# A change to a kernel

A Trainium2 kernel in raw Bass. Each change is traced through the code before it is run; then its result is given, and at the end why.

## The inputs

From the reference program:

~~~python
kernel_name = 'mk_gps_d1_gnn_r32_a7fd4b'
~~~

The reference program's inputs, by name, type and shape:

~~~text
x: float32 [10000, 512]
src: int32 [10000]
dst: int32 [10000]
L0_gnn_label: int32 [1]
L0_gnn_W1_l: float32 [512, 512]
L0_gnn_W1_r: float32 [512, 512]
L0_gnn_b1: float32 [512]
L0_gnn_W2_l: float32 [512, 512]
L0_gnn_W2_r: float32 [512, 512]
L0_gnn_b2: float32 [512]
L0_mix_w_qkv: float32 [512, 1536]
L0_mix_proj_mat: float32 [8, 64, 64]
L0_mix_w_proj: float32 [512, 512]
L0_mix_b_proj: float32 [512]
L0_ffn_Wr: float32 [512, 8]
L0_ffn_br: float32 [8]
L0_ffn_W1: float32 [8, 512, 64]
L0_ffn_b1: float32 [8, 64]
L0_ffn_W2: float32 [8, 64, 512]
L0_ffn_b2: float32 [8, 512]
~~~

## The kernel

This version passes the check below. Parts that the changes do not touch are left out, as marked.

~~~python
from contextlib import ExitStack
import concourse.bass as bass
from concourse import mybir
P = 128
D = 512
KC = D // P
TG = 4
GROUP = TG * P
N = 10000
NG = 4 * -(-N // (4 * GROUP))
NP = NG * GROUP
NT = NG * TG
PAIRS = NG // 2
TRASH = NP - P
HEADS, HD = 8, 64
EXP, EH = 8, 64
SLOTS = 21
EDGE_FROM, EDGE_EXTRA = 8, 10
AW = 520
LOW = 32
STACK = LOW + EXP
EPS = 1e-5
ALU = mybir.AluOpType
ACT = mybir.ActivationFunctionType
F32 = mybir.dt.float32
F32R = mybir.dt.float32r
I32 = mybir.dt.int32
U32 = mybir.dt.uint32
def need(eng, sem, value):
    if not (isinstance(value, int) and value <= 0):
        eng.wait_ge(sem, value)
def active(t, lag, count):
    return not isinstance(t, int) or 0 <= t - lag < count
def turns(eng, body, tail, head=1, last=0, skip=0):
    for k in range(skip, 8 * head):
        body(k // 8, k % 8)
    with eng.Fori(head, PAIRS - last) as it:
        for k in range(8):
            body(it, k)
    for k in range(8 * last):
        body(PAIRS - last + k // 8, k % 8)
    for k in range(tail):
        body(PAIRS, k)
def group_turns(eng, body, tail, head=1, last=0):
    for b in range(2 * head):
        body(b // 2, b % 2)
    with eng.Fori(head, PAIRS - last) as it:
        for b in range(2):
            body(it, b)
    for b in range(2 * last):
        body(PAIRS - last + b // 2, b % 2)
    for b in range(tail):
        body(PAIRS + b // 2, b % 2)
def quad_turns(eng, body, tail, last=0):
    for k in range(4):
        body(0, k)
    with eng.Fori(1, NG // 4 - last) as it:
        for k in range(4):
            body(it, k)
    for k in range(4 * last):
        body(NG // 4 - last + k // 4, k % 4)
    for k in range(tail):
        body(NG // 4, k)
def lagged(turn, k, lag, per=8):
    return turn + (k - lag) // per, (k - lag) % per
def build(nc, x, src, dst, w1lT, w1rT, b1, w2lT, w2rT, b2, wqT, wkT, wv, pmat, wproj, bproj,
          wr, br, f1, fb1, f2, fb2, ident_in, tri_in, bmask_in, hmask_in, trash_in, expand_in,
          iota_in, out):
    with ExitStack() as ctx:
        def sb(name, shape, dt=F32):
            return ctx.enter_context(nc.sbuf_tensor(name, shape, dt))
        def sem(name):
            return ctx.enter_context(nc.semaphore(name))
        def split_d(name, shape):
            return [nc.dram_tensor(f"{name}_{n}_d", shape, F32) for n in ("high", "low")]
        hT_d = split_d("hT", [NG, P, KC * GROUP])
        w1l_d, w2r_d, f1_d, f2_d = (split_d(w, [P, KC * D]) for w in ("w1l", "w2r", "f1", "f2"))
        q_d = nc.dram_tensor("q_d", [NG, P, KC * GROUP], F32)
        r_d = nc.dram_tensor("r_d", [NG, P, KC * GROUP], F32)
        agg1_d = nc.dram_tensor("agg1_d", [NP, AW], F32)
        agg2_d = nc.dram_tensor("agg2_d", [NP, D], F32)
        y_d = nc.dram_tensor("y_d", [NP, D], F32)
        part_d = nc.dram_tensor("part_d", [NG, P, TG * D], F32)
        agg1_g = agg1_d.ap().rearrange("(g p j) w -> g p (j w)", p=P, j=TG)
        agg2_g = agg2_d.ap().rearrange("(g p j) w -> g p (j w)", p=P, j=TG)
        y_g = y_d.ap().rearrange("(g p j) w -> g p (j w)", p=P, j=TG)
        x_g = x.rearrange("(g p j) w -> g p (j w)", p=P, j=TG)
# ... lines 88 to 91 left out
        bank = [ctx.enter_context(nc.psum_tensor(f"bank{i}", [P, D], F32)) for i in range(8)]
# ... lines 93 to 102 left out
        KS = sb("KS", [P, KC, STACK])
# ... lines 104 to 107 left out
        def at(name, first, count=1, dt=F32, shape=None):
            return nc.alloc_sbuf_tensor_at(name, shape or [P, count, TG, D], dt,
                                           offset=base + int(first * TG * D * 4))
        def halves(name, first, count=1):
            return [at(f"{name}_high", first, count, F32R), at(f"{name}_low", first + count, count, F32R)]
# ... lines 113 to 117 left out
        E = at("head_expand", 9.5, dt=F32R, shape=[P, KC, P])
# ... lines 119 to 142 left out
        def router(name, place, cols, dt=F32):
            return nc.alloc_sbuf_tensor_at(name, [P, TG, cols], dt,
                                           offset=base + (19 * TG * D + 2 * D + 128 + place * TG * EXP) * 4)
# ... lines 146 to 155 left out
        G = sb("G", [P, 4, D])
        G_low = nc.alloc_sbuf_tensor_at("G_low", [P, 4, D], F32R, offset=nc.sbuf_base - 4 * D * 4)
        S = sb("S", [P, 4, P], F32R)
# ... lines 159 to 162 left out
        O = sb("O", [P, 4, AW])
# ... lines 164 to 173 left out
        def pair(name):
            return [sem(f"{name}{b}") for b in range(2)]
# ... lines 176 to 230 left out
        def prepared(eng):
            eng.drain().then_inc(s_prep, 1)
            eng.wait_ge(s_prep, 5)
        def need_apart(eng, sem, value):
            need(eng, sem, value)
            if not isinstance(value, int):
                eng.sem_inc(s_past[eng.engine], 1)
        def flat(buf, b=0):
            return buf[:, b].rearrange("p c n -> p (c n)").bitcast(F32)
        def chunks(psum):
            return psum[:, :].rearrange("p (c n) -> p c n", c=KC)
        def low_half(eng, out_, full, high):
            return eng.tensor_tensor(out_, full, high.bitcast(F32), ALU.subtract)
        def kpn(w):
            return w.rearrange("(c p) n -> p c n", p=P)
        LAG = ({"gather": 2, "stats": 4, "norm": 5, "build": 5, "high": 5, "sum": 6, "scatter": 7},
               {"gather": 0, "build": 2, "high": 2, "sum": 3, "scatter": 4})
        mix_edges, done = [], 0
        for t in range(32):
            now = 0 if t < EDGE_FROM else 1 + (t % 2 if EDGE_EXTRA <= t < 32 else 0)
            mix_edges.append([(s // 8, s % 8) for s in range(done, done + now)])
            done += now
        ahead = done - 32
        def edge_steps(turn, k):
            t = 8 * turn + k
            if isinstance(t, int) and t < 32:
                return mix_edges[t]
            return [lagged(turn, k, -ahead)] if active(t, -ahead, NT + 5) else []
        def item(ph, turn, k, what):
            lag = LAG[ph][what]
            t = 8 * turn + k
            if not active(t, lag, NT):
                return None
            turn_l, kk = lagged(turn, k, lag)
            return t - lag, turn_l, kk // 4, kk % 4
        def edge_load(sp, ph, turn, b):
            g = 2 * turn + b
            need(sp, e_s, ph * NT + 4 * g - 4)
            need(sp, e_gl, ph * NT + 4 * g - 4)
            for to, of in ((esrc[:, b, :], src_g[g]), (edst[:, b, :], dst_g[g]),
                           (erow[:, b, :], dst_row[g].to_broadcast([P, GROUP]))):
                sp.dma_start(to, of).then_inc(e_in[b], 16)
        def gather(pool, ph, i, turn, b, j, table):
            if j == 0:
                need_apart(pool, e_in[b], 48 * (ph * PAIRS + turn + 1))
            need_apart(pool, e_mm, ph * NT + i - 3)
            pool.indirect_dma_start(G[:, j, :], None, table,
                                    bass.IndirectOffsetOnAxis(ap=esrc[:, b, j:j + 1], axis=0)
                                    ).then_inc(e_g[j], 16)
        def edge_gather(pool, ph, turn, k, table, skip=0):
            it = item(ph, turn, k, "gather")
            if it and not (isinstance(it[0], int) and it[0] < skip):
                gather(pool, ph, *it, table)
        def edge_scatter(pool, ph, turn, k, agg, width):
            it = item(ph, turn, k, "scatter")
            if it:
                i, _, _, j = it
                if ph == 0 and isinstance(i, int) and i == 0:
                    pool.wait_ge(s_z1, 16 * NG)
                need_apart(pool, e_o, ph * NT + i + 1)
                need_apart(pool, e_sc, 16 * (ph * NT + i))
                pool.indirect_dma_start(agg, bass.IndirectOffsetOnAxis(ap=eidx[:, j, 0:1], axis=0),
                                        O[:, j, 0:width], None, compute_op=ALU.add).then_inc(e_sc, 16)
# ... lines 294 to 319 left out
        def edge_pe(pe, ph, turn, k, psum):
            it = item(ph, turn, k, "sum")
            if it:
                i, _, _, j = it
                pe.wait_ge(e_s, ph * NT + i + 1)
                need(pe, e_o, ph * NT + i)
                pe.wait_ge(e_gl, ph * NT + i + 1)
                pe.matmul(psum, S[:, j, :], G_high[:, j % 2, :], start=True, stop=False)
                pe.matmul(psum, S[:, j, :], G_low[:, j, :], start=False, stop=True).then_inc(e_mm, 1)
        def edge_out(act, ph, turn, k, psum):
            it = item(ph, turn, k, "sum")
            if it:
                i, _, _, j = it
                act.wait_ge(e_mm, ph * NT + i + 1)
                need(act, e_sc, 16 * (ph * NT + i - 3))
                act.copy(O[:, j, 0:D], psum).then_inc(e_o, 1)
        def edge_high(act, ph, turn, k):
            it = item(ph, turn, k, "high")
            if it:
                i, turn1, b, j = it
                if ph == 0:
                    act.wait_ge(e_n, i + 1)
                else:
                    act.wait_ge(e_g[j], 16 * (NT // 4 + 2 * turn1 + b + 1))
                need(act, e_mm, ph * NT + i - 1)
                act.copy(G_high[:, j % 2, :], G[:, j, :]).then_inc(e_gh, 1)
        def edge_low(pool, ph, turn, k):
            it = item(ph, turn, k, "high")
            if it:
                i, _, _, j = it
                pool.wait_ge(e_gh, ph * NT + i + 1)
                low_half(pool, G_low[:, j, :], G[:, j, :], G_high[:, j % 2, :]).then_inc(e_gl, 1)
# ... lines 352 to 363 left out
        def _(sp):
# ... lines 365 to 386 left out
            def nodes(turn, k):
# ... lines 388 to 416 left out
                if isinstance(t, int) and t == NT - 2:
                    sp.wait_ge(a_tr, NT - TG)
                    sp.wait_ge(a_xl, NT - TG)
                    sp.dma_start(wps[:, 0], kpn(wproj)).then_inc(s_fw, 16)
            turns(sp, nodes, 7, head=5, last=1)
            sp.wait_ge(a_rp, NT)
            sp.wait_ge(s_kept, 32 * 4)
# ... lines 424 to 429 left out
            def hid_in(turn, b):
                g = 2 * turn + b
                sp.dma_start(flat(rin, b), r_d[g]).then_inc(b_rin[b], 16)
                sp.dma_start(bagg[:, b].rearrange("p j w -> p (j w)"), agg1_g[g]).then_inc(b_agg[b], 16)
# ... lines 434 to 438 left out
            def hidden(turn, b):
# ... lines 440 to 462 left out
                if isinstance(g, int) and g == 3:
                    sp.dma_start(flat(phq[0]), q_d[0]).then_inc(m_ph[0], 16)
            group_turns(sp, hidden, 1, head=2, last=1)
            for b in range(2):
                sp.wait_ge(b_yst[b], 16 * PAIRS)
# ... lines 468 to 473 left out
            sp.dma_start(craw[0:EXP, 2, :], expand_in.rearrange("e c p -> e (c p)")).then_inc(s_craw, 16)
            def mix(turn, k):
                b, j = k // 4, k % 4
                g = 2 * turn + b
                first = isinstance(g, int)
                if active(g, 1, NG) and j == 0 and not (first and g < 3):
                    turn1, b1_ = lagged(turn, b, 1, 2)
                    sp.wait_ge(m_p, 4 * (g - 2))
                    for n in range(2):
                        sp.dma_start(flat(mhT[n], b1_), hT_d[n][g - 1]).then_inc(m_ht[b1_], 16)
                if j == 1:
                    if active(g, 3, NG):
                        sp.wait_ge(m_po, 4 * (g - 2))
                        sp.dma_start(part_d[g - 3], flat(mx_, 1 - b)).then_inc(m_st[1 - b], 16)
                    if active(g, 1, NG) and not (first and g < 3):
                        turn1, b1_ = lagged(turn, b, 1, 2)
                        sp.wait_ge(m_st[b1_], 16 * turn1)
                        sp.dma_start(flat(mx_, b1_), x_g[g - 1]).then_inc(m_x[b1_], 16)
                if active(g, -1, NG) and j == 2 and not (first and g < 1):
                    turn1, b1_ = lagged(turn, b, -1, 2)
                    sp.wait_ge(m_qz, 4 * g)
                    sp.dma_start(flat(phq[b1_]), q_d[2 * turn1 + b1_]).then_inc(m_ph[b1_], 16)
                for turn_e, ke in edge_steps(turn, k):
                    if ke % 4 == 2:
                        turn1, b1_ = lagged(turn_e, ke // 4, -1, 2)
                        g1 = 2 * turn1 + b1_
                        if active(g1, 0, NG) and not (isinstance(g1, int) and g1 < 2):
                            edge_load(sp, 1, turn1, b1_)
                if first and g == 5 and j == 3:
                    sp.wait_ge(s_csp, 5)
                    for n in range(2):
                        sp.dma_start(flat(F1[n]), f1_d[n][:]).then_inc(s_f, 16)
            turns(sp, mix, 5, head=4, last=1)
            sp.wait_ge(m_p, NT - TG)
            sp.wait_ge(e_sc, 16 * 2 * NT)
            sp.dma_start(flat(fa[0]), agg2_g[0]).then_inc(f_a[0], 16)
            sp.wait_ge(m_qz, NT)
            sp.dma_start(flat(fx[0]), part_d[0]).then_inc(f_p[0], 16)
            mix(PAIRS, 5)
            sp.wait_ge(m_p, NT)
            sp.dma_start(flat(fa[1]), agg2_g[1]).then_inc(f_a[1], 16)
            mix(PAIRS + 1, 1)
            sp.wait_ge(m_st[0], 16 * PAIRS)
            sp.dma_start(flat(fx[1]), part_d[1]).then_inc(f_p[1], 16)
# ... lines 518 to 520 left out
            def ffn(turn, k):
                g, b = 4 * turn + k, k % 2
                if active(g, 0, NG) and not (isinstance(g, int) and g < 2):
                    need(sp, f_st[k], 16 * turn)
                    sp.dma_start(flat(fx[k]), part_d[g]).then_inc(f_p[k], 16)
                    need(sp, f_tr, 4 * (g - 1))
                    sp.dma_start(flat(fa[b]), agg2_g[g]).then_inc(f_a[b], 16)
                if active(g, 2, NG):
                    sp.wait_ge(f_out, 4 * (g - 1))
                    sp.dma_start(out_g[g - 2], flat(fx[(k - 2) % 4])).then_inc(f_st[(k - 2) % 4], 16)
            quad_turns(sp, ffn, 2)
            for k in range(4):
                sp.wait_ge(f_st[k], 16 * NG // 4)
        @block.gpsimd
        def _(pool):
            pool.memset(zs[:, :].bitcast(F32), 0.0)
            pool.memset(E[:, :, :].bitcast(F32), 0.0)
            pool.memset(zero[:, :], 0.0).then_inc(s_zero, 1)
            pool.memset(O[:, :, :], 0.0)
            pool.memset(nhalf[:, :], -0.5)
            pool.memset(mv[:, :, :], 1.0)
            pool.memset(ones[:, :], 1.0)
            pool.memset(acc[:, :], 0.0)
            for j in range(TG):
                gather(pool, 0, j, 0, 0, j, x)
            prepared(pool)
            def split(i, q):
                high, lo = (h[:, 0, q, :] for h in splits[i][1])
                pool.wait_ge(s_hi, 4 * i + q + 1)
                low_half(pool, lo, raw[:, 0, q, :], high).then_inc(s_split, 1)
            def nodes(turn, k):
                t = 8 * turn + k
                slot = 2 * (k % 2)
                if active(t, 0, NT + 4):
                    need_apart(pool, a_s2, t + 1)
                    pool.tensor_scalar(veps[:, slot:slot + 2], mv[:, slot:slot + 2, 1], EPS, None, ALU.add
                                       ).then_inc(a_ve, 1)
                    pool.wait_ge(a_ve, t + 1)
                    pool.tensor_tensor(rs[:, slot:slot + 2], veps[:, slot:slot + 2], nhalf[:, slot:slot + 2],
                                       ALU.pow).then_inc(a_s3, 1)
                edge_scatter(pool, 0, turn, k, agg1_d.ap(), AW)
                if active(t, 2, NT):
                    turn2, k2 = lagged(turn, k, 2)
                    pool.wait_ge(a_xh, t - 1)
                    need(pool, a_T, t - 5)
                    low_half(pool, axr[1][:, 0, k2 % 4, :], ax[:, k2 // 4, k2 % 4, :], axr[0][:, 0, k2 % 4, :]
                             ).then_inc(a_xl, 1)
                if active(t, 4, NT):
                    rows = 128 if not (isinstance(t, int) and t - 4 >= NT - TG) else (N - (NP - GROUP)) // TG
                    pool.wait_ge(a_phi, t - 3)
                    need(pool, a_ks, t - 4)
                    pool.tensor_tensor(acc[0:rows, :], acc[0:rows, :], low[0:rows, k % 4, :], ALU.add
                                       ).then_inc(a_ks, 1)
                edge_low(pool, 0, turn, k)
                edge_gather(pool, 0, turn, k, x, skip=TG)
                if isinstance(t, int) and t in quarter:
                    split(*quarter[t])
            turns(pool, nodes, 7, head=5)
            pool.wait_ge(e_sc, 16 * NT)
            for b in range(2):
                pool.wait_ge(b_yst[b], 16 * PAIRS)
            pool.wait_ge(s_z2, 16 * NG)
            def mix(turn, k):
                t = 8 * turn + k
                for te in edge_steps(turn, k):
                    edge_low(pool, 1, *te)
                    edge_gather(pool, 1, *te, y_d.ap())
                    edge_scatter(pool, 1, *te, agg2_d.ap(), D)
                if isinstance(t, int) and t == 10:
                    pool.tensor_scalar(expand[:, :, :].rearrange("p c n -> p (c n)"),
                                       trash[:, 0:1].to_broadcast([P, D]), 0.0, None, ALU.mult)
                    pool.tensor_scalar(fb2s[:, :], trash[:, 0:1].to_broadcast([P, D]), 0.0, None,
                                       ALU.mult).then_inc(s_zf, 1)
                    pool.memset(lgT[:, :], 0.0).then_inc(s_zf, 1)
                    for b in range(2):
                        pool.tensor_scalar(maskT[:, b, :], trash[:, 0:1].to_broadcast([P, GROUP]), 0.0, None,
                                           ALU.mult).then_inc(s_zf, 1)
            turns(pool, mix, 5, head=4, last=1)
            pool.wait_ge(e_sc, 16 * 2 * NT)
            def ffn(turn, b):
                for j in range(TG):
                    t = 4 * (2 * turn + b) + j
                    need_apart(pool, f_s2, t + 1)
                    pool.tensor_scalar(veps[:, j:j + 1], mv[:, j, 1:2], EPS, None, ALU.add
                                       ).then_inc(f_ve, 1)
                    pool.wait_ge(f_ve, t + 1)
                    pool.tensor_tensor(rs[:, j:j + 1], veps[:, j:j + 1], nhalf[:, j:j + 1], ALU.pow
                                       ).then_inc(f_s3, 1)
            group_turns(pool, ffn, 0)
        @block.scalar
        def _(act):
            for i in range(2 * KC):
                act.wait_ge(k_pe, i + 1)
                act.copy((Wk if i < KC else Wq)[0][:, 0, i % KC, :], bank[i][:, :]).then_inc(k_hi, 1)
            act.wait_ge(s_w, 16 * (len(consts) + 2))
            act.wait_ge(s_zero, 1)
            for o in (0, LOW):
                act.copy(E[o:o + HEADS, :, :].rearrange("e c p -> e (c p)"), low[o:o + HEADS, 0, :])
            prepared(act)
            def nodes(turn, k):
                t, b, j = 8 * turn + k, k // 4, k % 4
                if active(t, 4, NT):
                    act.wait_ge(a_phi, t - 3)
                    need(act, a_T, t - 5)
                    act.copy(aph[0][:, k % 2, :], low[:, k % 4, :]).then_inc(a_ph, 1)
                if active(t, 2, NT):
                    turn2, k2 = lagged(turn, k, 2)
                    act.wait_ge(a_xn, t - 1)
                    need(act, a_T, t - 5)
                    act.copy(axr[0][:, 0, k2 % 4, :], ax[:, k2 // 4, k2 % 4, :]).then_inc(a_xh, 1)
                if active(t, 6, NT):
                    turn6, k6 = lagged(turn, k, 6)
                    qr = qbuf[:, 0, k6 % 4, :]
                    act.wait_ge(a_qp, t - 5)
                    need(act, a_qr[k6 % 4], 32 * (2 * turn6 + k6 // 4))
                    act.activation(qr, bank[6][:, :], ACT.Relu, scale=-1.0).then_inc(a_qmin, 1)
                    act.wait_ge(a_qmin, t - 5)
                    act.activation(qr, qr, ACT.Exp, scale=-1.0).then_inc(a_qexp, 1)
                edge_out(act, 0, turn, k, bank[5][:, :])
                edge_high(act, 0, turn, k)
                if active(t, 3, NT):
                    lo = low[:, (k - 3) % 4, :]
                    act.wait_ge(a_kp, t - 2)
                    need(act, a_pl, t - 6)
                    need(act, a_ks, t - 6)
                    act.activation(lo, bank[7][:, :], ACT.Relu, scale=-1.0).then_inc(a_min, 1)
                    act.wait_ge(a_min, t - 2)
                    act.activation(lo, lo, ACT.Exp, scale=-1.0).then_inc(a_exp, 1)
                if active(t, 2, NT):
                    turn2, k2 = lagged(turn, k, 2)
                    b2_, j2 = k2 // 4, k2 % 4
                    act.wait_ge(a_tr, t - 1)
                    if j2 == 0:
                        g2 = 2 * turn2 + b2_
                        need(act, a_qp, 4 * (g2 - 1))
                        need(act, a_rp, 4 * (g2 - 1))
                        need(act, a_kp, 4 * (g2 - 1))
                    act.copy(xT[0][:, b2_, :, j2 * P:(j2 + 1) * P], chunks(bank[5])).then_inc(a_ev, 1)
                if active(t, 6, NT):
                    turn6, k6 = lagged(turn, k, 6)
                    act.wait_ge(a_rp, t - 5)
                    need(act, a_qr[k6 % 4], 32 * (2 * turn6 + k6 // 4))
                    act.copy(rbuf[:, 0, k6 % 4, :], bank[4][:, :]).then_inc(a_re, 1)
                if isinstance(t, int) and t in quarter:
                    i, q = quarter[t]
                    if q == 0:
                        act.wait_ge(s_raw, 16 * (i + 1))
# ... lines 668 to 670 left out
                    act.copy(splits[i][1][0][:, 0, q, :], raw[:, 0, q, :]).then_inc(s_hi, 1)
            turns(act, nodes, 7, head=5)
            act.wait_ge(a_T, NT)
            for i in range(KC // 2, KC):
# ... lines 675 to 678 left out
                    act.wait_ge(c_mb, 1)
                act.copy(M[0][:, 0, c, :], m0 if c == 0 else bank[c][:, :]).then_inc(c_mh, 1)
            act.wait_ge(s_late, 16 * len(late))
            act.wait_ge(s_z2, 16 * NG)
            for j in range(4):
                act.wait_ge(a_qr[j], 32 * NG)
            act.wait_ge(c_ml, KC)
            def y_out(turn, b, j):
                act.wait_ge(b_y, 4 * (2 * turn + b) + j + 1)
                act.copy(by[:, b, j, :], bank[4 + j % 2][:, :]).then_inc(b_yo, 1)
            def hidden(turn, b):
                g = 2 * turn + b
                if active(g, 0, NG):
                    for j in range(TG):
                        act.wait_ge(b_tr, 4 * g + j + 1)
                        if j == 0:
                            need(act, b_h, 4 * g)
                        act.copy(baT[0][:, 0, :, j * P:(j + 1) * P], chunks(bank[means[j]])).then_inc(b_ev, 1)
                if active(g, 1, NG):
                    turn1, b1_ = lagged(turn, b, 1, 2)
                    need(act, b_yst[b1_], 16 * turn1)
                    for j in range(TG):
                        y_out(turn1, b1_, j)
                if active(g, 0, NG):
                    for o in range(KC):
                        act.wait_ge(b_hs, 4 * g + o + 1)
                        act.activation(low[:, o, :], low[:, o, :], ACT.Tanh, bias=b1c[:, o:o + 1]
                                       ).then_inc(b_th, 1)
                        if o == 0:
                            need(act, b_y, 4 * g)
                            need(act, b_hst, 32 * g)
                        act.wait_ge(b_th, 4 * g + o + 1)
                        act.copy(bhT[0][:, 0, o, :], low[:, o, :]).then_inc(b_hh, 1)
            group_turns(act, hidden, 0, head=2)
            act.wait_ge(b_hl, NT)
            def mix(turn, k):
                t = 8 * turn + k
                edges = edge_steps(turn, k)
                for te in edges[0:1]:
                    edge_high(act, 1, *te)
                if active(t, 1, NT) and k % 4 == 1:
                    g = 2 * turn + k // 4
                    act.wait_ge(m_z, g + 1)
                    need(act, m_zb, 4 * g)
                    act.copy(zs[0:STACK, :], pd[0:STACK, :]).then_inc(m_zh, 1)
                if active(t, 3, NT):
                    turn3, kk = lagged(turn, k, 3)
                    act.wait_ge(m_qz, t - 2)
                    need(act, m_p, 4 * (2 * turn3 + kk // 4 - 1))
                    act.copy(mqz[0][:, kk // 4, kk % 4, :], low[:, kk % 4, :]).then_inc(m_qh, 1)
                for te in edges[0:1]:
                    edge_out(act, 1, *te, bank[7][:, :])
                for te in edges[1:]:
                    edge_high(act, 1, *te)
                    edge_out(act, 1, *te, bank[7][:, :])
                if isinstance(t, int) and t == 16:
                    act.wait_ge(s_zf, 1)
                    act.wait_ge(s_craw, 64)
                    raw_wr = craw[:, 0, 0:KC * EXP].rearrange("p (c e) -> p c e", c=KC)
                    act.copy(wrs[:, :, 0, :], raw_wr).then_inc(s_csp, 1)
                    act.copy(fb2s[LOW:STACK, :], craw[LOW:STACK, 1, :])
                    act.copy(fb2s[0:EXP, :], craw[0:EXP, 1, :]).then_inc(s_csp, 1)
                    act.copy(expand[0:EXP, :, :].rearrange("e c p -> e (c p)"), craw[0:EXP, 2, :]
                             ).then_inc(s_csp, 1)
            act.wait_ge(b_yst[1], 16 * (PAIRS - 1))
            for j, steps in enumerate(((0, 1), (2, 3), (4,), ())):
                y_out(PAIRS - 1, 1, j)
                for k in steps:
                    mix(0, k)
            turns(act, mix, 5, head=4, last=1, skip=5)
            act.wait_ge(s_zf, 4)
            def ffn(turn, k):
                g, b = 4 * turn + k, k % 2
                if active(g, 1, NG):
                    for c in range(KC):
                        act.wait_ge(f_h1, 4 * (g - 1) + c + 1)
                        need(act, f_hl, 4 * (g - 2) + c + 1)
                        act.activation(frelu[:, 0, c, :], bank[2 + c % 2][:, :], ACT.Relu,
                                       bias=fb1c[:, c:c + 1]).then_inc(f_re, 1)
                        act.wait_ge(f_hm, 4 * (g - 1) + c + 1)
                        if c == 0:
                            need(act, f_h2, 4 * (g - 1))
                        act.copy(fhm[0][:, 0, c, :], frelu[:, 0, c, :]).then_inc(f_hh, 1)
                if active(g, 0, NG):
                    for j in range(TG):
                        act.wait_ge(f_tr, 4 * g + j + 1)
                        if j == 0:
                            need(act, f_h1, 4 * (g - 1))
                        act.copy(fxT[0][:, b, :, j * P:(j + 1) * P], chunks(bank[turned[j]])).then_inc(f_ev, 1)
                    act.wait_ge(f_r, g + 1)
                    need(act, f_lt, g)
                    act.activation(lgT[0:2 * EXP, :], bank[5][0:2 * EXP, :], ACT.Identity, bias=brc[:, 0:1]
                                   ).then_inc(f_l, 1)
                    act.wait_ge(f_d, g + 1)
                    act.activation(tope[:, :, 0], topd[:, :, 0], ACT.Exp).then_inc(f_e, 1)
                    act.wait_ge(f_mt, g + 1)
                    act.copy(maskT[0:STACK, b, :], bank[5][0:STACK, :]).then_inc(f_mtc, 1)
            quad_turns(act, ffn, 1)
        @block.vector
        def _(dve):
            dve.memset(blockP[:, :, :], 0.0).then_inc(s_z, 1)
            for i in range(2 * KC):
                dve.wait_ge(k_hi, i + 1)
                w = Wk if i < KC else Wq
                low_half(dve, w[1][:, 0, i % KC, :], bank[i][:, :], w[0][:, 0, i % KC, :]).then_inc(k_lo, 1)
            dve.wait_ge(s_w, 16 * (len(consts) + 2))
            dve.tensor_tensor(bias[:, :], bias[:, :], low[:, 1, :], ALU.add)
            prepared(dve)
            def nodes(turn, k):
                t, b, j = 8 * turn + k, k // 4, k % 4
                slot = 2 * (k % 2)
                edge = item(0, turn, k, "stats")
                if active(t, 0, NT + 4):
                    need(dve, a_s2, t)
                if active(t, 0, NT):
                    if j == 0:
                        dve.wait_ge(a_x[b], 16 * (turn + 1))
                    dve.bn_stats(st[:, :], ax[:, b, j, :]).then_inc(a_s1, 1)
                if edge:
                    i, turn4, b4, j4 = edge
                    dve.wait_ge(e_g[j4], 16 * (2 * turn4 + b4 + 1))
                    dve.bn_stats(est[:, :], G[:, j4, :]).then_inc(e_st, 1)
                need(dve, a_s3, t - 1)
                if active(t, 0, NT):
                    need_apart(dve, a_s1, t + 1)
                    last = dve.bn_aggr(mv[:, slot, :], st[:, :])
                if edge:
                    need_apart(dve, e_st, t - 3)
                    last = dve.bn_aggr(mv[:, slot + 1, :], est[:, :])
                if active(t, 0, NT + 4):
                    last.then_inc(a_s2, 1)
                if active(t, 4, NT):
                    dve.wait_ge(a_ph, t - 3)
                    need(dve, a_T, t - 5)
                    low_half(dve, aph[1][:, k % 2, :], low[:, k % 4, :], aph[0][:, k % 2, :]).then_inc(a_pl, 1)
                edge_build(dve, 0, turn, k)
                if active(t, 1, NT):
                    turn1, k1 = lagged(turn, k, 1)
                    xr = ax[:, k1 // 4, k1 % 4, :]
# ... lines 818 to 836 left out
                if active(t, 2, NT):
# ... lines 838 to 840 left out
                    low_half(dve, xT[1][:, k2 // 4, :, cols], chunks(bank[5]), xT[0][:, k2 // 4, :, cols]
                             ).then_inc(a_tl, 1)
            turns(dve, nodes, 6, head=5)
            dve.wait_ge(a_T, NT)
            for i in range(KC // 2):
# ... lines 846 to 865 left out
            def mean(turn, b):
                g = 2 * turn + b
                agg = bagg[:, b]
                dve.wait_ge(b_agg[b], 16 * (turn + 1))
                dve.tensor_scalar(rd[:, b, :], agg[:, :, D], 1.0, None, ALU.max).then_inc(b_d, 1)
                dve.wait_ge(b_d, 2 * g + 1)
                dve.reciprocal(rd[:, b, :], rd[:, b, :]).then_inc(b_d, 1)
                dve.wait_ge(b_d, 2 * g + 2)
                dve.tensor_copy(rdeg[:, bass.ds(4 * g, TG)], rd[:, b, :])
                for j in range(TG):
                    dve.tensor_scalar(agg[:, j, 0:D], agg[:, j, 0:D], rd[:, b, j:j + 1], None,
                                      ALU.mult).then_inc(b_ag, 1)
            def hidden(turn, b):
                g = 2 * turn + b
                if isinstance(g, int) and g == 0:
                    mean(0, 0)
                for j in range(TG):
                    dve.wait_ge(b_ev, 4 * g + j + 1)
                    cols = slice(j * P, (j + 1) * P)
                    low_half(dve, baT[1][:, 0, :, cols], chunks(bank[means[j]]), baT[0][:, 0, :, cols]
                             ).then_inc(b_al, 1)
                if active(g, -1, NG):
                    mean(*lagged(turn, b, -1, 2))
                def low_of(o):
                    dve.wait_ge(b_hh, 4 * g + o + 1)
                    low_half(dve, bhT[1][:, 0, o, :], low[:, o, :], bhT[0][:, 0, o, :]).then_inc(b_hl, 1)
                for o in range(KC):
                    if o == 0:
                        dve.wait_ge(b_rin[b], 16 * (turn + 1))
                    dve.wait_ge(b_h, 4 * g + o + 1)
                    dve.tensor_tensor(low[:, o, :], bank[2 + o % 2][:, :], rin[:, b, o, :], ALU.add
                                      ).then_inc(b_hs, 1)
                    if o >= 1:
                        low_of(o - 1)
                low_of(KC - 1)
            group_turns(dve, hidden, 0, head=2, last=1)
            def mix(turn, k):
                t = 8 * turn + k
                if active(t, 3, NT):
                    turn3, kk = lagged(turn, k, 3)
                    dve.wait_ge(m_zb, t - 2)
                    dve.tensor_tensor(low[:, kk % 4, :], phq[kk // 4][:, 0, kk % 4, :], bank[kk % 2][:, :],
                                      ALU.mult).then_inc(m_qz, 1)
                for te in edge_steps(turn, k):
                    edge_build(dve, 1, *te)
                if active(t, 9, NT):
                    turn9, kk = lagged(turn, k, 9)
                    xr = mx_[:, kk // 4, kk % 4, :]
                    if kk % 4 == 0:
                        dve.wait_ge(m_x[kk // 4], 16 * (turn9 + 1))
                    dve.wait_ge(m_p, t - 8)
                    dve.tensor_tensor(xr, bank[4 + kk % 2][:, :], xr, ALU.add).then_inc(m_po, 1)
                if active(t, 4, NT):
                    turn4, kk = lagged(turn, k, 4)
                    dve.wait_ge(m_qh, t - 3)
                    low_half(dve, mqz[1][:, kk // 4, kk % 4, :], low[:, kk % 4, :],
                             mqz[0][:, kk // 4, kk % 4, :]).then_inc(m_ql, 1)
                if active(t, 0, NT) and k % 4 == 0:
                    g = 2 * turn + k // 4
                    dve.wait_ge(m_den, g + 1)
                    need(dve, m_zl, g)
                    dve.reciprocal(pd[0:STACK, :], bank[2][0:STACK, :]).then_inc(m_z, 1)
                if active(t, 1, NT) and k % 4 == 1:
                    g = 2 * turn + k // 4
                    dve.wait_ge(m_zh, g + 1)
                    low_half(dve, zs[LOW:STACK, :], pd[LOW:STACK, :], zs[LOW:STACK, :]).then_inc(m_zl, 1)
                if isinstance(t, int) and t == 17:
                    dve.wait_ge(s_csp, 3)
                    low_half(dve, wrs[:, :, 1, :], craw[:, 0, 0:KC * EXP].rearrange("p (c e) -> p c e", c=KC),
                             wrs[:, :, 0, :]).then_inc(s_csp, 1)
                    high = fb2s[LOW:STACK, :]
                    low_half(dve, high, craw[LOW:STACK, 1, :], high).then_inc(s_csp, 1)
            turns(dve, mix, 9, head=4, last=1)
            def pre(turn, k, j):
                g, b = 4 * turn + k, k % 2
                if not active(g, 0, NG):
                    return
                x2, xn = fx[k][:, 0, j, :], fa[b][:, 0, j, :]
                t = 4 * g + j
                if j == 0:
                    dve.wait_ge(f_p[k], 16 * (turn + 1))
                    dve.wait_ge(f_a[b], 16 * (2 * turn + k // 2 + 1))
                    dve.tensor_copy(rd[:, b, :], rdeg[:, bass.ds(4 * g, TG)]).then_inc(f_rd, 1)
                    dve.wait_ge(f_rd, g + 1)
                dve.scalar_tensor_tensor(x2, xn, rd[:, b, j:j + 1], x2, ALU.mult, ALU.add
                                         ).then_inc(f_x2, 1)
                dve.wait_ge(f_x2, t + 1)
                dve.bn_stats(st[:, :], x2).then_inc(f_s1, 1)
                need_apart(dve, f_s1, t + 1)
                dve.bn_aggr(mv[:, j, :], st[:, :]).then_inc(f_s2, 1)
            def norm(turn, k, j):
                g = 4 * turn + k
                if active(g, 0, NG):
                    dve.wait_ge(f_s3, 4 * g + j + 1)
                    dve.tensor_scalar(fa[k % 2][:, 0, j, :], fx[k][:, 0, j, :], mv[:, j, 0:1],
                                      rs[:, j:j + 1], ALU.subtract, ALU.mult).then_inc(f_xn, 1)
            for j in range(TG):
                pre(0, 0, j)
            for j in range(TG):
                norm(0, 0, j)
            def ffn(turn, k):
                g, b, k1 = 4 * turn + k, k % 2, (k - 1) % 4
                def out_tile(j):
                    dve.wait_ge(f_h2, 4 * (g - 1) + j + 1)
                    x2 = fx[k1][:, 0, j, :]
                    dve.tensor_tensor(x2, bank[6 + j % 2][:, :], x2, ALU.add).then_inc(f_out, 1)
                for c in range(KC):
                    if active(g, 1, NG):
                        dve.wait_ge(f_re, 4 * (g - 1) + c + 1)
                        dve.wait_ge(f_m, 4 * (g - 1) + c + 1)
                        hm = frelu[:, 0, c, :]
                        dve.tensor_tensor(hm, hm, bank[4][:, :], ALU.mult).then_inc(f_hm, 1)
                        dve.wait_ge(f_hh, 4 * (g - 1) + c + 1)
                        low_half(dve, fhm[1][:, 0, c, :], frelu[:, 0, c, :], fhm[0][:, 0, c, :]
                                 ).then_inc(f_hl, 1)
                if active(g, 0, NG):
                    for j in range(TG):
                        cols = slice(j * P, (j + 1) * P)
                        dve.wait_ge(f_ev, 4 * g + j + 1)
                        low_half(dve, fxT[1][:, b, :, cols],
                                 bank[turned[j]][:, :].rearrange("p (c n) -> p c n", c=KC),
                                 fxT[0][:, b, :, cols]).then_inc(f_tl, 1)
                nxt = turn + (k + 1) // 4, (k + 1) % 4
                if active(g, 1, NG):
                    out_tile(0)
                pre(*nxt, 0)
                pre(*nxt, 1)
                if active(g, 1, NG):
                    out_tile(1)
                if active(g, 0, NG):
                    dve.wait_ge(f_lt, g + 1)
                    dve.tensor_copy(lg2[:, :, :], bank[4][:, :].rearrange("p (j e) -> p j e", j=TG)[:, :, 0:2 * EXP]
                                    ).then_inc(f_ch, 1)
                    dve.wait_ge(f_ch, 7 * g + 1)
                    dve.tensor_tensor(lg[:, :, :], lg2[:, :, 0:EXP], lg2[:, :, EXP:], ALU.add
                                      ).then_inc(f_ch, 1)
                    need_apart(dve, f_ch, 7 * g + 2)
                    for j in range(TG):
                        ins = dve.max(mx[:, j, :], lg[:, j, :])
                    ins.then_inc(f_ch, 1)
                    dve.wait_ge(f_ch, 7 * g + 3)
                    dve.tensor_tensor(topd[:, :, 0], mx[:, :, 0], mx[:, :, 0], ALU.subtract).then_inc(f_d, 1)
# ... lines 1008 to 1033 left out
        def _(pe):
# ... lines 1035 to 1044 left out
            THREE = ((0, 0), (0, 1), (1, 0))
            def product(out_, lhs, rhs, start=True, stop=True, fourth=None):
                for c in range(KC):
                    if c == KC - 1 and fourth:
                        pe.wait_ge(*fourth)
                    for i, (l, r) in enumerate(THREE):
                        last = pe.matmul(out_, lhs(l, c), rhs(r, c), start=start and c == 0 and i == 0,
                                         stop=stop and c == KC - 1 and i == 2)
                return last
            def turn_tile(psum, row):
                for c in range(KC):
                    last = pe.transpose(psum[:, c * P:(c + 1) * P], row[:, c * P:(c + 1) * P], ident[:, :])
                return last
            def nodes(turn, k):
# ... lines 1059 to 1090 left out
                if active(t, 5, NT):
# ... lines 1092 to 1101 left out
                    last.then_inc(a_T, 1)
            turns(pe, nodes, 6, head=5)
            pe.wait_ge(a_ks, NT)
            pe.wait_ge(a_re, NT)
# ... lines 1106 to 1127 left out
            def y_product(g, j):
                need(pe, b_yo, 4 * (g - 1) + j - 1)
                product(bank[4 + j % 2][:, :], lambda n, c: bhT[n][:, 0, c, j * P:(j + 1) * P],
                        lambda n, c: W2l[n][:, 0, c, :], fourth=(b_hl, 4 * g) if j == 0 else None
                        ).then_inc(b_y, 1)
            def hidden(turn, b):
# ... lines 1134 to 1140 left out
                    pe.wait_ge(b_hl, 4 * g - 1)
                    for j in range(TG):
                        y_product(g, j)
                if active(g, 0, NG):
                    if isinstance(g, int) and g == 0:
                        pe.wait_ge(s_w1l, 32)
                    for o in range(KC):
                        need(pe, b_hs, 4 * g + o - 1)
                        if o == 0:
                            pe.wait_ge(b_al, 4 * (g + 1))
                        product(bank[2 + o % 2][:, :], lambda n, c: W1l[n][:, 0, c, o * P:(o + 1) * P],
                                lambda n, c: baT[n][:, 0, c, :]).then_inc(b_h, 1)
            group_turns(pe, hidden, 0, head=2)
            def denominators(turn, b):
                g = 2 * turn + b
                pe.wait_ge(m_ph[b], 16 * (turn + 1))
                need(pe, m_z, g)
                for c in range(KC):
                    last = pe.matmul(bank[2][0:STACK, :], KS[:, c, :], phq[b][:, 0, c, :],
                                     start=c == 0, stop=c == KC - 1)
                last.then_inc(m_den, 1)
            def spread(turn, k):
                t = 8 * turn + k
                if active(t, 2, NT):
                    turn2, k2 = lagged(turn, k, 2)
                    if k2 % 4 == 0:
                        pe.wait_ge(m_zl, 2 * turn2 + k2 // 4 + 1)
                    need(pe, m_qz, t - 3)
                    pe.matmul(bank[k2 % 2][:, :], E[:, k2 % 4, :], zs[:, :], start=True, stop=True
                              ).then_inc(m_zb, 1)
            pe.wait_ge(b_hs, NT - 1)
            denominators(0, 0)
            pe.wait_ge(b_hl, NT - 1)
            y_product(NG, 0)
            denominators(0, 1)
            y_product(NG, 1)
            spread(0, 2)
            spread(0, 3)
            y_product(NG, 2)
            spread(0, 4)
            spread(0, 5)
            y_product(NG, 3)
            pe.wait_ge(b_yo, NT)
            pe.wait_ge(s_w2r, 32)
            def mix(turn, k):
                t, b, j = 8 * turn + k, k // 4, k % 4
                late = isinstance(t, int) and t == 8
                if active(t, 0, NT) and j == 0 and not late:
                    denominators(turn, b)
                spread(turn, k)
                edges = edge_steps(turn, k)
                for te in edges[0:1]:
                    edge_pe(pe, 1, *te, bank[7][:, :])
                if active(t, 8, NT):
                    turn8, kk = lagged(turn, k, 8)
                    b8, j8 = kk // 4, kk % 4
                    if j8 == 0:
                        pe.wait_ge(m_ht[b8], 32 * (turn8 + 1))
                        pe.wait_ge(m_ql, t - 8 + 4)
                    need(pe, m_po, t - 9)
                    pp, cols = bank[4 + j8 % 2][:, :], slice(j8 * P, (j8 + 1) * P)
                    product(pp, lambda n, c: mhT[n][:, b8, c, cols], lambda n, c: W2r[n][:, 0, c, :],
                            stop=False)
                    product(pp, lambda n, c: mqz[n][:, b8, c, cols], lambda n, c: M[n][:, 0, c, :],
                            start=False).then_inc(m_p, 1)
                if late:
                    denominators(turn, b)
                for te in edges[1:]:
                    edge_pe(pe, 1, *te, bank[7][:, :])
            turns(pe, mix, 8, head=4, last=1, skip=6)
            pe.wait_ge(s_csp, 5)
            pe.wait_ge(e_o, 2 * NT)
            pe.wait_ge(m_qz, NT)
            def ffn(turn, k):
                g, b, b1_ = 4 * turn + k, k % 2, (k - 1) % 2
                def second_layer(j):
                    if not active(g, 1, NG):
                        return
                    need(pe, f_out, 4 * (g - 1) + j - 1)
                    po, cols = bank[6 + j % 2][:, :], slice(j * P, (j + 1) * P)
                    pe.matmul(po, maskT[:, b1_, cols], fb2s[:, :], start=True, stop=False)
                    if j == 0:
                        pe.wait_ge(f_hl, 4 * g - 1)
                    product(po, lambda n, c: fhm[n][:, 0, c, cols], lambda n, c: F2[n][:, 0, c, :],
                            start=False, fourth=(f_hl, 4 * g) if j == 0 else None).then_inc(f_h2, 1)
                if isinstance(g, int) and g == 1:
                    pe.wait_ge(s_f, 64)
                if active(g, 1, NG):
                    pe.wait_ge(f_tl, 4 * g)
                    for c in range(KC):
                        need(pe, f_re, 4 * (g - 1) + c - 1)
                        product(bank[2 + c % 2][:, :], lambda n, i: F1[n][:, 0, i, c * P:(c + 1) * P],
                                lambda n, i: fxT[n][:, b1_, i, :]).then_inc(f_h1, 1)
                        if c == 0:
                            pe.wait_ge(f_mtc, g)
                        need(pe, f_hm, 4 * (g - 1) + c)
                        pe.matmul(bank[4][:, :], expand[:, c, :], maskT[:, b1_, :], start=True, stop=True
                                  ).then_inc(f_m, 1)
                if active(g, 0, NG):
                    for j in range(TG):
                        pe.wait_ge(f_xn, 4 * g + j + 1)
                        if j == 3:
                            need(pe, f_re, 4 * g - 1)
                        if isinstance(g, int) and g == 0 and j == 2:
                            pe.wait_ge(m_po, NT)
                        turn_tile(bank[turned[j]], fa[b][:, 0, j, :]).then_inc(f_tr, 1)
                second_layer(0)
                if active(g, 0, NG):
                    pe.wait_ge(f_tl, 4 * (g + 1))
                    for c in range(KC):
                        for n in range(2):
                            last = pe.matmul(bank[5][0:2 * EXP, :],
                                             wrs[:, c, :, :].rearrange("p n e -> p (n e)"),
                                             fxT[n][:, b, c, :], start=c == 0 and n == 0,
                                             stop=c == KC - 1 and n == 1)
                    last.then_inc(f_r, 1)
                second_layer(1)
                if active(g, 0, NG):
                    need_apart(pe, f_l, g + 1)
                    for j in range(TG):
                        last = pe.transpose(bank[4][:, j * P:(j + 1) * P], lgT[:, j * P:(j + 1) * P], ident[:, :])
                    last.then_inc(f_lt, 1)
                second_layer(2)
                second_layer(3)
                if active(g, 0, NG):
                    need_apart(pe, f_oh, g + 1)
                    for j in range(TG):
                        last = pe.transpose(bank[5][0:STACK, j * P:(j + 1) * P], onehot[:, j, :], ident[:, :])
                    last.then_inc(f_mt, 1)
            quad_turns(pe, ffn, 1)
def kernel(x, src, dst, L0_gnn_label, L0_gnn_W1_l, L0_gnn_W1_r, L0_gnn_b1, L0_gnn_W2_l, L0_gnn_W2_r,
           L0_gnn_b2, L0_mix_w_qkv, L0_mix_proj_mat, L0_mix_w_proj, L0_mix_b_proj, L0_ffn_Wr, L0_ffn_br,
           L0_ffn_W1, L0_ffn_b1, L0_ffn_W2, L0_ffn_b2):
    import numpy as np
    import concourse.bacc as bacc
    from concourse.bass_utils import run_bass_kernel_spmd
    def lay(a):
        return np.ascontiguousarray(a)
    p = np.arange(P)
# ... lines 1280 to 1287 left out
    arrays = {
# ... lines 1289 to 1306 left out
        "expand_in": (np.arange(EXP * EH).reshape(1, KC, P) // EH
                      == np.arange(EXP)[:, None, None]).astype(np.float32),
        "iota_in": np.tile(np.where(np.arange(STACK) % LOW < EXP, np.arange(STACK) % LOW, -1
# ... lines 1310 to 1313 left out
    for name, a in arrays.items():
        feeds["in_" + name] = a
        args[name] = nc.dram_tensor("in_" + name, a.shape, mybir.dt.from_np(a.dtype),
                                    kind="ExternalInput").ap()
    out = nc.dram_tensor("out", (NP, D), F32, kind="ExternalOutput").ap()
# ... lines 1319 to 1322 left out
~~~

## The check

Each version is built for the chip and then run in the instruction-level simulator with its race detector on. The run must end, and the outputs must be finite and agree with the reference within bounds. A version can fail by a data race, a semaphore race, a deadlock, NaN or inf, wrong values, a read of memory that it has not written, or a refusal by the build. The simulator fills memory that was never written with NaN and refuses most reads of bytes that still belong to an earlier tile.

## Change 1, to the kernel above

~~~diff
--- before.py
+++ after.py
@@ -15,7 +15,7 @@
 HEADS, HD = 8, 64
 EXP, EH = 8, 64
 SLOTS = 21
-EDGE_FROM, EDGE_EXTRA = 8, 10
+EDGE_FROM, EDGE_EXTRA = 6, 32
 AW = 520
 LOW = 32
 STACK = LOW + EXP
@@ -595,7 +595,7 @@
                     for b in range(2):
                         pool.tensor_scalar(maskT[:, b, :], trash[:, 0:1].to_broadcast([P, GROUP]), 0.0, None,
                                            ALU.mult).then_inc(s_zf, 1)
-            turns(pool, mix, 5, head=4, last=1)
+            turns(pool, mix, 11, head=4, last=1)
             pool.wait_ge(e_sc, 16 * 2 * NT)
             def ffn(turn, b):
                 for j in range(TG):
@@ -745,7 +745,7 @@
                 y_out(PAIRS - 1, 1, j)
                 for k in steps:
                     mix(0, k)
-            turns(act, mix, 5, head=4, last=1, skip=5)
+            turns(act, mix, 11, head=4, last=1, skip=5)
             act.wait_ge(s_zf, 4)
             def ffn(turn, k):
                 g, b = 4 * turn + k, k % 2
@@ -935,7 +935,7 @@
                              wrs[:, :, 0, :]).then_inc(s_csp, 1)
                     high = fb2s[LOW:STACK, :]
                     low_half(dve, high, craw[LOW:STACK, 1, :], high).then_inc(s_csp, 1)
-            turns(dve, mix, 9, head=4, last=1)
+            turns(dve, mix, 11, head=4, last=1)
             def pre(turn, k, j):
                 g, b = 4 * turn + k, k % 2
                 if not active(g, 0, NG):
@@ -1207,7 +1207,7 @@
                     denominators(turn, b)
                 for te in edges[1:]:
                     edge_pe(pe, 1, *te, bank[7][:, :])
-            turns(pe, mix, 8, head=4, last=1, skip=6)
+            turns(pe, mix, 11, head=4, last=1, skip=6)
             pe.wait_ge(s_csp, 5)
             pe.wait_ge(e_o, 2 * NT)
             pe.wait_ge(m_qz, NT)
~~~

### Trace

1. The diff, hunk by hunk.
   - `EDGE_FROM, EDGE_EXTRA = 6, 32` alters `mix_edges`, `done` and `ahead`. These steer `edge_steps` on all five queues in phase 1: buffers `G`, `G_high`, `G_low`, `S`, `O`, `esrc`/`edst`/`erow`, `bank[7]`, and semaphores `e_in`, `e_g`, `e_gh`, `e_gl`, `e_s`, `e_mm`, `e_o`, `e_sc`.
   - The pool `mix` tail goes from 5 to 11.
   - The act tail goes from 5 to 11, with `skip=5` kept.
   - The dve tail goes from 9 to 11.
   - The pe tail goes from 8 to 11, with `skip=6` kept. The SP tail stays at 5.

2. Constants. NG = 4·5 = 20, NT = 80, PAIRS = 10. The old table gave t=8,9 one step each and t=10..31 33 steps, so done = 35 and ahead = 3. The new table gives one step for each of t=6..31, so done = 26 and ahead = -6. `t < 32` never reaches the second term. At t=31 s=25. At t=32 `lagged(4, 0, 6)` = (3, 2), so s=26. The sequence has no gap and no repeat.

3. Do the tails drain the edges? `active(t, 6, 85)` holds up to t=90. The last scatter, item 79 with lag 4, is at s=83, t=89. The last sum and `edge_out` are at s=82, t=88; the last high, low and build are at s=81, t=87. Tail 11 covers t=80..90, so `e_sc` reaches 16·160 and `e_o` reaches 160.

4. SP still has tail 5, t=80..84. Does it issue every load? A load comes at `ke % 4 == 2` for g1 = group+1. Group 19 needs s=74, which is t=80, inside the tail. The later `mix(PAIRS, 5)` has s=79 and `mix(PAIRS + 1, 1)` has s=83; both have ke%4 = 3, so no load is added after the `e_sc` wait.

5. Could that load come too late and close a cycle? Group 19 waits for `e_s` and `e_gl` at 80+72=152, so item 71, made at s=73, t=79. Ahead of it in the same SP call is `m_p` 72, which PE gives at t=79. The `m_po` 72 wait comes at t=81, after the load. In general group g1 loads at t=4·g1+4, its first gather is at t=4·g1+6 and its first build at 4·g1+8. SP's `m_qz` wait at t=4·g1+6 needs DVE's first instruction there, before any build of that group.

6. First trips. Act runs `mix(0,0..4)` among the last `y_out` calls, then t=5 on; the first edge step is t=6, so nothing is skipped. PE starts at t=6, and its first sum is s=3, t=9. Pool gathers item 0 at t=6, after `b_yst` 16·PAIRS on both buffers, so `y_d` is complete. DVE and act want item 0 at s=2, t=8; every `y_out` is ahead of that on act and every `y_product` ahead on PE. Phase 1 loads of groups 0 and 1 are in omitted lines.

7. Middle trip, s=t-6. Act `edge_out` of item s-3 needs PE at the same t. In PE's earlier work there, `spread` needs `m_zl` and `m_qz` from t-1, and the sum needs `e_gl`, `e_s` and `e_o` from step s-1. Pool's gather of s needs `e_mm` for item s-4, PE step s-1. Scatter s-4 needs `e_o` of act step s-1. DVE's `m_p` wait is PE at t-1. All edges point to the same or an earlier trip without a loop. The inside of `edge_build` is left out; its lag of 2 is unaltered.

8. Loop range: turns 4..8 give s=26..65 and loads up to group 16, so always-true `active` is safe there.

9. Tail calls with k=8..10: DVE's `active(t, 9, NT)` admits t=88 only, with `lagged(10, 8, 9)` = (9, 7), item 79. PE's lag 8 block stops at t=87 and act's lag 3 block at t=82. `k // 4` = 2 indexes nothing, because its uses are under `active(t, 0, NT)`, `active(t, 1, NT)` and PE's `late` (t == 8), and those guards are false. Edge calls take indices from `lagged`: (10, 10, 6) becomes (10, 4).

10. Does any overwrite lose an order it had? Pool's zeroing at t=10 now follows five edge steps instead of three. Act's t=16 copies follow 11 instead of 12, but wait for `s_zf` and `s_craw` explicitly. At the end SP waits for full `e_sc` before `fa[0]`, now later relative to the mix, plus `m_p`, `m_qz` and `m_st`.

11. `bank[7]` at the FFN start: `pe.wait_ge(e_o, 2 * NT)` keeps PE off it until act has read item 79. The Trainium skill's PSUM page makes same-bank, same-quadrant overlap of two engines an error; the `e_mm`/`e_o` pair prevents it in the mix too. Pool's ffn follows `e_sc` 16·160.

12. Weighing. No fault was found. The riskiest place is the unextended SP tail, closed by the group 19 load at t=80. The small remainder lies in omitted `edge_build` and overlays. The forecast is a pass.

Verdict before the run: it passes the check (chance of passing: 90 in 100).

### Result

The version passed the check. It also gave the right result on a Trainium2 chip.

## Why change 1 passed

A near version deadlocked:

~~~text
DeadlockException: Deadlock detected!
simulate(): machine quiescent with 6 timeline(s) still parked — deadlock:
  Core 0: ACT waits for PL, PL waits for SP, SP waits for ACT.
  The program has branches, so an instruction said to be still to come may never run.
  Core 0: ACT is stuck at I-4785 (EventSemaphore, just before kernel.py:345): edge_gathered0 (Sem121) is 320 and must be >= 336. PL I-2298 (DMACopy, kernel.py:277) would add 16, but comes 3 instructions after I-2294, where PL is stuck; 11 more instructions would add to it.
[cut]
~~~

From that version to this one:

~~~diff
--- before.py
+++ after.py
@@ -16,5 +16,5 @@
 EXP, EH = 8, 64
 SLOTS = 21
-EDGE_FROM, EDGE_EXTRA = 0, 32
+EDGE_FROM, EDGE_EXTRA = 6, 32
 AW = 520
 LOW = 32
@@ -596,5 +596,5 @@
                         pool.tensor_scalar(maskT[:, b, :], trash[:, 0:1].to_broadcast([P, GROUP]), 0.0, None,
                                            ALU.mult).then_inc(s_zf, 1)
-            turns(pool, mix, 5, head=4, last=1)
+            turns(pool, mix, 11, head=4, last=1)
             pool.wait_ge(e_sc, 16 * 2 * NT)
             def ffn(turn, b):
@@ -746,5 +746,5 @@
                 for k in steps:
                     mix(0, k)
-            turns(act, mix, 5, head=4, last=1, skip=5)
+            turns(act, mix, 11, head=4, last=1, skip=5)
             act.wait_ge(s_zf, 4)
             def ffn(turn, k):
@@ -936,5 +936,5 @@
                     high = fb2s[LOW:STACK, :]
                     low_half(dve, high, craw[LOW:STACK, 1, :], high).then_inc(s_csp, 1)
-            turns(dve, mix, 9, head=4, last=1)
+            turns(dve, mix, 11, head=4, last=1)
             def pre(turn, k, j):
                 g, b = 4 * turn + k, k % 2
@@ -1208,5 +1208,5 @@
                 for te in edges[1:]:
                     edge_pe(pe, 1, *te, bank[7][:, :])
-            turns(pe, mix, 8, head=4, last=1, skip=6)
+            turns(pe, mix, 11, head=4, last=1, skip=6)
             pe.wait_ge(s_csp, 5)
             pe.wait_ge(e_o, 2 * NT)
~~~

The weak place is the hand-over from phase 0. Pool may gather from `y_d` only after `pool.wait_ge(b_yst[b], 16 * PAIRS)`, that is 160. The last store needs all four `y_out(PAIRS - 1, 1, j)`, and ACT interleaves these with `mix(0, 0)` to `mix(0, 4)`. The line that keeps it right is `now = 0 if t < EDGE_FROM ...` with `EDGE_FROM` 6. Those five calls then carry no edge step, and ACT's first `edge_high` comes at t=8, after every `y_out`.

With `EDGE_FROM` 0, item 0's `edge_high` falls at t=2, inside `for k in steps` after `y_out` 1 and before `y_out` 2. It waits for `e_g[0]` >= 16·(20+0+0+1) = 336. The message shows ACT stuck at exactly that: `edge_gathered0` is 320 and must be >= 336. The gather comes 3 instructions after the place where PL is stuck, likely the `b_yst[1]` wait. SP's store would raise that semaphore but needs ACT's remaining `y_out`. The store lines are left out; the message gives the chain ACT, PL, SP, ACT. The rule comes from the code and the message: an in-order queue must not wait for something that needs its own later instruction. The tails of 11 cover the shift from `ahead` 0 to -6.

The trace in hindsight. The forecast was right. Step 6 decided it: "every `y_out` is ahead of that on act" is the fact that opens the cycle which the near version closes; pool's gather after `b_yst` 16·PAIRS is a link of that cycle. Steps 3 and 4 rightly settle the drain: the last scatter at t=89 and the group 19 load at t=80. Step 12 ranked the SP tail as riskiest, whereas the near version broke at the start. Step 6 rested on unseen loads of groups 0 and 1, and step 7 on `edge_build`; the passing runs in the simulator and on the chip leave no failure there.

To carry over. When a software-pipelined phase is moved earlier or later, check its first step on each queue against instructions of the previous phase still to come on that queue, and recount each queue's tail to the last lagged item.
